# Two attention layers over 64-node graphs with gating and layer normalization

A Trainium2 kernel in Tile, and a series of changes to it. Each change is traced through the code, then its result is given.

Phase A takes pairs of 128-row tiles through the graph attention layer: `hidden`, `gate` and `value` are seven-product block multiplications on the tensor engine, and `attend` runs 33 steps per tile on the engine and DMA queues. Phase B takes quads of tiles through query/key attention and a fifteen-product output projection, then normalizes each row and stores it. `Beat` is a host-side clock: every product advances it, and `beat.at` and `beat.start` place the other work at fixed times, which fixes the issue order under `tc.manual_schedule()`. The SBUF areas `zone`, `places` and `qk` and the per-side buffers are reused by hand, so a read must be issued before the write that replaces its data. Pool tags such as `dense` and `y` hand out slots that return only after the last use of the earlier tile.

## The inputs

The reference program's inputs, by name, type and shape:

~~~text
x: float32 [128, 64, 768]
adj: bool [128, 64, 64]
L0_gnn_W: float32 [12, 768, 64]
L0_gnn_b: float32 [64]
L0_gnn_w_src: float32 [12, 64, 1]
L0_gnn_w_dst: float32 [12, 64, 1]
L0_gnn_H_w: float32 [768, 768]
L0_gnn_H_b: float32 [768]
L1_gnn_Wq: float32 [768, 768]
L1_gnn_bq: float32 [768]
L1_gnn_Wk: float32 [768, 768]
L1_gnn_bk: float32 [768]
L1_gnn_Wv: float32 [768, 768]
L1_gnn_bv: float32 [768]
L1_gnn_Wf: float32 [768, 768]
L1_gnn_bf: float32 [768]
~~~

## The kernel

This version passes the check below. Parts that the changes do not touch are left out, as marked.

~~~python
import heapq
import math
from contextlib import ExitStack
import concourse.bass as bass
import concourse.tile as tile
from concourse import mybir
from concourse._compat import with_exitstack
from concourse.masks import make_identity
F32 = mybir.dt.float32
U8 = mybir.dt.uint8
U16 = mybir.dt.uint16
AF = mybir.ActivationFunctionType
ALU = mybir.AluOpType
AX = mybir.AxisListType
PSUM = bass.MemoryType.PSUM
DRAM = bass.MemoryType.DRAM
P = 128
N = 64
D = 768
KC = D // P
KH = KC // 2
HALF = D // 2
THIRD = D // 3
H0, E0 = 12, 64
H1, E1 = 6, 128
BANK = 512
EP = E0 + 2
LEAKY = 0.2
EPS = 1e-5
NEG = -float(2**60)
X11, X12, X21, X22, S1, S2, S3, S4 = range(8)
W11, W21, W22, T1, T2, T3, N4 = range(7)
TURNS = (
# ... lines 34 to 41 left out
FIFTEEN = (
# ... lines 43 to 58 left out
W_SUMS = (
# ... lines 60 to 75 left out
NEGATED = (0, 4)
X_SUMS = (
    ("3", "A0", "A2", ALU.subtract),
    ("12", "3", "A3", ALU.add),
    ("2", "A5", "A4", ALU.subtract),
    ("11", "2", "3", ALU.subtract),
    ("14", "A0", "A3", ALU.add),
    ("7", "A1", "A3", ALU.add),
    ("0", "A1", "A4", ALU.add),
    ("10", "0", "A5", ALU.subtract),
    ("5", "A0", "A1", ALU.subtract),
    ("1", "10", "A2", ALU.subtract),
    ("6", "A3", "A4", ALU.subtract),
)
SLOTS = {
    "A0": 0, "5": 0, "A1": 1, "A2": 2, "A3": 12, "A4": 13, "6": 13, "A5": 14,
    "3": 3, "12": 4, "2": 5, "11": 6, "14": 7, "7": 8, "0": 9, "10": 10, "1": 11,
}
FREED = {"A2": "A2", "A5": "A5", "A3": "A3", "5": "A0", "A1": "A1", "6": "A4"}
KEYS = (
# ... lines 96 to 100 left out
    (
        8.84, 11.28, 14.38, 9.75, 18.17, 20.20, 20.41, 20.64, 15.67, 19.33, 20.97,
        23.32, 23.59, 24.62, 24.84, 25.90, 27.54, 29.20, 29.91, 32.56, 33.08, 33.50,
        34.21, 34.61, 35.85, 36.16, 36.25, 36.88, 38.23, 14.62, 20.58, 21.55, 5.31,
    ),
)
FIRST_KEYS = (
    (
        (
            7.30, 8.42, 11.50, 8.19, 12.19, 14.50, 14.76, 14.89, 11.54, 17.99, 15.15,
            15.17, 15.52, 18.41, 19.39, 21.69, 23.72, 26.15, 26.31, 27.17, 27.75, 28.71,
            29.26, 30.33, 33.18, 34.13, 35.27, 35.86, 39.11, 15.41, 21.02, 22.80, 9.19,
        ),
        (
            8.80, 9.00, 13.78, 11.92, 12.01, 15.72, 15.83, 15.87, 13.82, 23.32, 19.70,
            20.58, 21.10, 23.37, 24.39, 24.67, 27.57, 29.73, 30.19, 32.26, 32.47, 32.59,
            33.08, 33.10, 34.28, 35.83, 36.62, 36.84, 39.74, 14.57, 15.41, 22.26, 5.31,
        ),
    ),
    (
        (
            7.11, 7.74, 9.44, 11.47, 13.51, 13.72, 14.07, 14.80, 16.89, 20.73, 14.98,
            16.33, 17.32, 18.31, 18.71, 20.99, 23.30, 25.33, 26.19, 26.22, 27.77, 27.77,
            28.33, 28.46, 28.97, 30.32, 34.83, 35.25, 39.50, 14.82, 25.50, 27.55, 9.19,
        ),
        (
            9.59, 9.73, 12.30, 13.34, 15.30, 17.56, 18.57, 18.68, 19.34, 24.26, 19.97,
            20.09, 21.15, 22.78, 23.21, 23.90, 26.80, 29.76, 30.49, 31.63, 32.60, 32.89,
            33.74, 34.77, 35.36, 36.41, 36.90, 37.00, 38.50, 16.23, 18.47, 20.43, 5.31,
        ),
    ),
)
SUMS = (42.40, 42.75, 43.18)
X_BLOCKS = (14.97, 20.25, 20.39)
MASKS = 7.19
FIRST_X_BLOCKS = {1: (2.01, 18.22, 19.86), 2: (17.02, 30.55, 37.15)}
GATE_SUMS = (4.29, 5.74, 7.17, 10.09)
ONE_MORE, VALUE_SUMS = 7.66, 21.30
class Beat:
    def __init__(self):
        self.now, self.events, self.issued = 0, [], 0
    def at(self, time, work, order=0):
        heapq.heappush(self.events, (time, order, self.issued, work))
        self.issued += 1
    def soon(self, work):
        self.at(self.now + 1.6, work)
    def start(self, line, after=0):
        self.issued += 1
        order = self.issued
        def step(time):
            wait = next(line, None)
            if wait is not None:
                self.at(time + wait, lambda: step(time + wait), order)
        time = self.now + after + 0.7
        self.at(time, lambda: step(time), order)
    def product(self, emit, then, length=1):
        emit()
        self.at(self.now + 1.5 * length, then)
        self.tick(length)
    def tick(self, length=1):
        while self.events and self.events[0][0] < self.now + length:
            heapq.heappop(self.events)[-1]()
        self.now += length
    def until(self, there):
        while not there():
            self.tick()
    def drain(self):
        while self.events:
            self.tick()
@with_exitstack
# ... lines 171 to 191 left out
):
# ... lines 193 to 197 left out
    const = ctx.enter_context(tc.tile_pool(name="const", bufs=1))
    dram = ctx.enter_context(tc.tile_pool(name="dram", bufs=1, space=DRAM))
    tiny = ctx.enter_context(tc.tile_pool(name="tiny", bufs=3))
    def sb(pool, shape, tag, name, bufs=None, dtype=F32):
        return pool.tile(shape, dtype, tag=tag, name=name, bufs=bufs)
    ident = const.tile([P, P], F32, name="ident")
    make_identity(nc, ident)
    power = const.tile([P, 1], F32, name="power")
    nc.vector.memset(power, -0.5)
    three = const.tile([P, 1], F32, name="three")
    nc.vector.memset(three, 3.0)
    bv_sb = const.tile([P, KC], F32, name="bv_sb")
    bq_sb = const.tile([P, H1], F32, name="bq_sb")
    bk_sb = const.tile([P, H1], F32, name="bk_sb")
    places = [const.tile([P, 7, KH, HALF], F32, name=f"w_{i}") for i in range(3)]
    place = {"w0": 0, "h_w": 1, "wv": 2, "wq": 0, "wk": 1, "wf": 2}
    def prepared(w, name, engine):
        t = places[place[name]]
        blocks = w.rearrange("(k c p) (m n) -> k m p c n", k=2, p=P, m=2)
        for at, k, m in ((W11, 0, 0), (T3, 0, 1), (W22, 1, 1), (W21, 1, 0)):
            nc.sync.dma_start(t[:, at], blocks[k, m])
            yield t
        yield from sums_of_weights(engine, t)
    def sums_of_weights(engine, t):
        engine.tensor_tensor(t[:, T1], t[:, T3], t[:, W11], ALU.subtract)
        yield 1
        engine.tensor_tensor(t[:, T2], t[:, W22], t[:, T1], ALU.subtract)
        yield 1
        engine.tensor_tensor(t[:, T3], t[:, W22], t[:, T3], ALU.subtract)
        yield 1
        engine.tensor_tensor(t[:, N4], t[:, W21], t[:, T2], ALU.subtract)
    def thirds(w, name, engine, gap, blocks):
        t = fifteen(name)
        for k in range(3):
            for m in range(3):
                to = t[:, 3 * k + m]
                if len(blocks.shape) == 6:
                    to = to.rearrange("p c (r e) -> p c r e", r=2)
                    for c in range(2):
                        nc.sync.dma_start(to[:, c], blocks[k, m][:, c])
                        yield gap
                else:
                    nc.sync.dma_start(to, blocks[k, m])
                    yield gap
        ready[f"{name}_raw"] = t
        yield 3
        while not ready.get(f"{name}_used", True):
            yield 1
        for to, a, b, op in W_SUMS:
            if engine is nc.vector:
                plus(t[:, to], t[:, a], t[:, b], op)
            else:
                engine.tensor_tensor(t[:, to], t[:, a], t[:, b], op)
            yield gap
        for to in NEGATED:
            nc.scalar.mul(t[:, to], t[:, to], -1.0)
            yield gap
        ready[f"{name}_sb"] = t
    def fifteen(name):
        t = places[place[name]].rearrange("p a b c -> p (a b c)")[:, 0 : 15 * 2 * THIRD]
        return t.rearrange("p (a c n) -> p a c n", a=15, c=2)
    def by_head(w, name, engine, gap):
        yield from thirds(w, name, engine, gap, w.rearrange("(k c p) (r n e) -> k n p c r e", k=3, c=2, r=2, n=3))
    def heads(ap, n):
        return ap.rearrange("p (h e) -> p h e", h=n)
    def over_heads(ap, n):
        return ap.unsqueeze(1).to_broadcast([P, n, ap.shape[1]])
    def per_head(ap, k):
        return ap.unsqueeze(2).to_broadcast([P, ap.shape[1], k])
    def halves(ap):
        return ap.bitcast(U16).rearrange("p (n k) -> p k n", k=2)
    def by_halves(ap):
        return ap.bitcast(U16).rearrange("p (k n) -> p k n", k=2)
    def plus(to, a, b, op=ALU.add):
        nc.vector.scalar_tensor_tensor(to, a, 1.0, b, ALU.mult, op)
    def row(w, name, pool):
        t = pool.tile([P, w.shape[0]], F32, name=name)
        nc.sync.dma_start(t, w.partition_broadcast(P))
        return t
    def sums_of_tokens(engine, s, b11, b12, b21, b22):
        if engine is nc.vector:
            plus(s[:, 0], b21, b22)
            plus(s[:, 1], s[:, 0], b11, ALU.subtract)
            yield 1
            plus(s[:, 2], b11, b21, ALU.subtract)
            plus(s[:, 3], b12, s[:, 1], ALU.subtract)
        else:
            engine.tensor_tensor(s[:, 0], b21, b22, ALU.add)
            engine.tensor_tensor(s[:, 1], s[:, 0], b11, ALU.subtract)
            yield 1
            engine.tensor_tensor(s[:, 2], b11, b21, ALU.subtract)
            engine.tensor_tensor(s[:, 3], b12, s[:, 1], ALU.subtract)
    def by_token(name, blocks, w, reads):
# ... lines 291 to 307 left out
    def variance_to_scale(y, eps, name):
        stats = tiny.tile([P, 2, nc.vector.BN_STATS_DIM], F32, tag="stats", name=f"st_{name}")
        for i in range(2):
            nc.vector.bn_stats(stats[:, i, :], y[:, i * HALF : (i + 1) * HALF])
        mv = tiny.tile([P, nc.vector.BN_AGGR_DIM], F32, tag="mv", name=f"mv_{name}")
        nc.vector.bn_aggr(mv, stats.rearrange("p a b -> p (a b)"))
        rs = tiny.tile([P, 2], F32, tag="rs", name=f"rs_{name}")
# ... lines 315 to 319 left out
    x1_there = [dram.tile([P, D], F32, name=f"x1_there_{t}") for t in range(n_tiles)]
    v_there = [dram.tile([P, D], F32, name=f"v_there_{t}") for t in range(n_tiles)]
    ops_there = [dram.tile([P, 2, 2, KC, P], F32, name=f"ops_there_{q}") for q in range(n_quads)]
    zone = const.tile([P, 15 * 2 * 2 * P], F32, name="zone")
    qk = const.tile([P, 2, 3, 4 * P], F32, name="qk")
    def in_zone(at, *shape):
        size = math.prod(shape)
        letters = " ".join("abc"[: len(shape)])
        sizes = dict(zip("abc", shape))
        return zone[:, at : at + size].rearrange(f"p ({letters}) -> p {letters}", **sizes)
    ready, dense = {}, []
    quads = {q: {"q": q} for q in range(n_quads)}
    def operand(name):
        return in_zone(SLOTS[name] * BANK, 2, 2, P)
    def load_third(q, name):
        m, k = divmod(int(name[1]), 3)
        t = operand(name)
        for i in range(2):
            nc.sync.dma_start(t[:, :, i, :], ops_there[q][:, i, m, 2 * k : 2 * k + 2, :])
        quads[q].setdefault("raw", set()).add(name)
    def sums_of_quad(q):
        there, made = quads[q].setdefault("raw", set()), set()
        for name, a, b, op in X_SUMS:
            while name in ("5", "6") and "raw_used" not in ready or not all(n in there or n in made for n in (a, b)):
                yield 0.5
            to, a, b = (operand(n).rearrange("p a b c -> p (a b c)") for n in (name, a, b))
            nc.gpsimd.tensor_tensor(to, a, b, op)
            made.add(name)
            yield 0.5
        quads[q]["operands"] = True
    def queries(q, r):
        by_feature(f"q_{q}_{r}_", ready["wq_sb"], r, bq_sb, qk[:, 0])
    def keys(q, r, then=None):
        by_feature(f"k_{q}_{r}_", ready["wk_sb"], r, bk_sb, qk[:, 1], then)
    def plain(name, w, r, b_sb, to_all):
        for m in (1, 0):
            for n in range(3):
                ps = sb(dense[0], [P, BANK], "dense", f"{name}{n}_{m}")[:, 0 : 2 * P]
                bias = b_sb[:, 3 * r + n : 3 * r + n + 1]
                part_of = to_all[:, n, m * 2 * P : (m + 1) * 2 * P]
                for k in range(3):
                    def emit():
                        for c in range(2):
                            nc.tensor.matmul(
                                ps,
                                lhsT=w[:, 3 * k + n, c, r * P : (r + 1) * P],
                                rhs=operand(f"A{3 * m + k}")[:, c].rearrange("p i t -> p (i t)"),
                                start=(k == 0 and c == 0),
                                stop=(k == 2 and c == 1),
                            )
                    def read(ps=ps, part_of=part_of, bias=bias):
                        nc.scalar.activation(part_of, ps, AF.Identity, bias=bias)
                    beat.product(emit, read if k == 2 else (lambda: None), 4 / 9)
    def by_feature(name, w, r, b_sb, to_all, then=None):
        sums, seen = {}, set()
        for at, xb, wb, to in FIFTEEN:
            begun = at in sums
            if not begun:
                sums[at] = sb(dense[0], [P, BANK], "dense", f"{name}{at}")[:, 0 : 2 * P]
            ps = sums[at]
            def emit():
                for c in range(2):
                    nc.tensor.matmul(
                        ps,
                        lhsT=w[:, wb, c, r * P : (r + 1) * P],
                        rhs=operand(xb)[:, c].rearrange("p i t -> p (i t)"),
                        start=(c == 0 and not begun),
                        stop=(c == 1),
                        skip_group_check=True,
                    )
            def read(ps=ps, to=to):
                for sign, b in to:
                    m, n = divmod(b, 3)
                    part_of = to_all[:, n, m * 2 * P : (m + 1) * 2 * P]
                    if b in seen:
                        nc.vector.tensor_tensor(part_of, part_of, ps, ALU.add if sign > 0 else ALU.subtract)
                    else:
                        seen.add(b)
                        bias = b_sb[:, 3 * r + n : 3 * r + n + 1]
                        nc.scalar.activation(part_of, ps, AF.Identity, bias=bias, scale=float(sign))
            beat.product(emit, read, 2 / 3)
            if then and xb in FREED:
                then(FREED[xb])
    def phase_a(pa, ps_a, dst_pool):
        def x_blocks(p):
            t = in_zone(6 * D if p == 1 else 0, KC, 2, P)
            nc.sync.dma_start(t, xT[:, p])
            b = [t[:, 0:KH, 0], t[:, KH:KC, 0], t[:, 0:KH, 1], t[:, KH:KC, 1]]
            s = x1_sums if p == 1 else in_zone(2 * D, 4, KH, P)
            blocks[p] = b + [s[:, i] for i in range(4)]
            yield
            yield from sums_of_tokens(nc.gpsimd if p else nc.vector, s, *b)
        def now(line, steps):
            for _ in range(steps):
                t = next(line, None)
            return t
        x1_sums = pa.tile([P, 4, KH, P], F32, name="x1_sums")
# ... lines 417 to 425 left out
        def row_at(w, i):
            t = shared[:, i * D : (i + 1) * D]
            nc.sync.dma_start(t, w.partition_broadcast(P))
            return t
# ... lines 430 to 432 left out
        for time in GATE_SUMS:
            beat.at(time, lambda: next(h_w_line, None))
        w_src_sb = row_at(w_src, 1)
        h_b_sb = row_at(h_b, 2)
        b0_sb = row(b0, "b0_sb", pa)
        beat.at(ONE_MORE, lambda: nc.vector.tensor_scalar(b0_sb, b0_sb, 1.0, None, ALU.add))
        less_one = const.tile([P, 1], F32, name="less_one")
        nc.vector.memset(less_one, -1.0)
        wv_line = prepared(wv, "wv", nc.gpsimd)
        wv_sb = now(wv_line, 4)
        for i in range(4):
            beat.at(VALUE_SUMS + i, lambda: next(wv_line, None))
        for to, vector in ((bv_sb, bv), (bq_sb, bq), (bk_sb, bk)):
            nc.sync.dma_start(to, vector.rearrange("(c p) -> p c", p=P))
        th_d, bc_e, xg_parts, elu_turned, gates, mixes = (
            [pa.tile([P, D], F32, name=f"{n}_{i}") if n != "th_d" or i else None for i in range(2)]
# ... lines 449 to 451 left out
        h_of_tile = [pa.tile([P, H0, EP], F32, name=f"h_{i}") for i in range(3)]
        hx_of = [pa.tile([P, 6, EP], F32, name=f"hx_{i}") for i in range(2)]
        def part(name):
            return sb(pa, [P, HALF], "part", name, 8)
        def tiles_of(p):
            return 4 * (p // 2) + p % 2, 4 * (p // 2) + p % 2 + 2
        def hidden(p, A, B):
            u = {}
            def h_of(S, m):
                return S["h"][:, 6 * m : 6 * m + 6, 0:E0]
            def th_of(S, m):
                return heads(S["th"][:, m * HALF : (m + 1) * HALF], 6)
            def half_done(S, m):
                beat.soon(lambda: nc.scalar.activation(th_of(S, m), h_of(S, m), AF.Tanh))
            def p1(ps):
                u[1] = part(f"h1_{p}")
                nc.scalar.copy(u[1], ps)
            def p6(ps):
                u[2] = part(f"h2_{p}")
                nc.vector.tensor_tensor(u[2], u[1], ps, ALU.add)
            def p2(ps):
                nc.scalar.copy(h_of(A, 0), heads(ps, 6))
                nc.scalar.activation(th_of(A, 0), heads(ps, 6), AF.Tanh)
            def p5(ps):
                u[3] = part(f"h3_{p}")
                nc.vector.tensor_tensor(u[3], u[1], ps, ALU.add)
            def p7(ps):
                nc.vector.tensor_tensor(h_of(B, 1), heads(u[3], 6), heads(ps, 6), ALU.add)
                half_done(B, 1)
            def p4(ps):
                nc.vector.tensor_tensor(h_of(B, 0), heads(u[1], 6), heads(ps, 6), ALU.add)
                nc.scalar.activation(th_of(B, 0), h_of(B, 0), AF.Tanh)
            def p3(ps):
                nc.vector.tensor_tensor(h_of(A, 1), heads(u[2], 6), heads(ps, 6), ALU.add)
                nc.scalar.activation(th_of(A, 1), h_of(A, 1), AF.Tanh)
            by_token(f"h_{p}_", blocks[p], w0_sb, dict(P1=p1, P2=p2, P3=p3, P4=p4, P5=p5, P6=p6, P7=p7))
        def gate(p, A, B):
            u = {}
            def g_of(S, m):
                return S["g"][:, m * HALF : (m + 1) * HALF]
            def p1(ps):
                u[1] = part(f"g1_{p}")
                nc.vector.tensor_tensor(u[1], h_b_sb[:, HALF:D], ps, ALU.add)
                u[4] = part(f"g4_{p}")
                nc.vector.tensor_tensor(u[4], h_b_sb[:, 0:HALF], ps, ALU.add)
            def p6(ps):
                u[2] = part(f"g2_{p}")
                nc.vector.tensor_tensor(u[2], u[1], ps, ALU.add)
            def p2(ps):
                nc.vector.tensor_tensor(g_of(A, 0), h_b_sb[:, 0:HALF], ps, ALU.add)
            def p5(ps):
                u[3] = part(f"g3_{p}")
                nc.vector.tensor_tensor(u[3], u[1], ps, ALU.add)
            def p7(ps):
                nc.vector.tensor_tensor(g_of(B, 1), u[3], ps, ALU.add)
            def p4(ps):
                nc.vector.tensor_tensor(g_of(B, 0), u[4], ps, ALU.add)
            def p3(ps):
                nc.vector.tensor_tensor(g_of(A, 1), u[2], ps, ALU.add)
            by_token(f"g_{p}_", blocks[p], h_w_sb, dict(P1=p1, P2=p2, P3=p3, P4=p4, P5=p5, P6=p6, P7=p7))
        def value(p):
            A, B = tiles_of(p)
            u = {}
            def kept(t, m, name):
                r = part(name)
                to = v_there[t][:, m * HALF : (m + 1) * HALF]
                beat.soon(lambda: nc.sync.dma_start(to, r))
                return r
            def p1(ps):
                u[1] = part(f"v1_{p}")
                nc.scalar.copy(u[1], ps)
            def p6(ps):
                u[2] = part(f"v2_{p}")
                nc.vector.tensor_tensor(u[2], u[1], ps, ALU.add)
            def p2(ps):
                nc.scalar.copy(kept(A, 0, f"v11_{p}"), ps)
            def p5(ps):
                u[3] = part(f"v3_{p}")
                nc.vector.tensor_tensor(u[3], u[1], ps, ALU.add)
            def p7(ps):
                nc.vector.tensor_tensor(kept(B, 1, f"v22_{p}"), u[3], ps, ALU.add)
            def p4(ps):
                nc.vector.tensor_tensor(kept(B, 0, f"v21_{p}"), u[1], ps, ALU.add)
            def p3(ps):
                nc.vector.tensor_tensor(kept(A, 1, f"v12_{p}"), u[2], ps, ALU.add)
            by_token(f"v_{p}_", x1_blocks.pop(p), wv_sb, dict(P1=p1, P2=p2, P3=p3, P4=p4, P5=p5, P6=p6, P7=p7))
        def attend(S, begin):
# ... lines 539 to 542 left out
            m = tiny.tile([P, 2, H0], F32, tag="m0", name=f"m0_{t}")
# ... lines 544 to 547 left out
            def rows_in():
                nc.sync.dma_start(xs, x[t * P : (t + 1) * P, :])
            def tanh_of_gate():
                nc.scalar.activation(g, g, AF.Tanh, scale=0.5)
            def rest_of_gate():
                nc.scalar.activation(xg, g, AF.Identity, bias=three, scale=-1.0)
            def rest_of_x():
                nc.gpsimd.tensor_scalar(xs, xs, 1.0, None, ALU.add)
                nc.gpsimd.tensor_tensor(xg, xg, xs, ALU.mult)
            def targets():
                nc.gpsimd.tensor_tensor(bc, th, w_dst_sb, ALU.mult)
            def target_sums():
                S["dst"] = tiny.tile([P, H0], F32, tag="dst", name=f"dst_{t}")
                nc.vector.tensor_reduce(S["dst"], heads(bc, H0), AX.X, ALU.add)
            def spread():
                there = sb(dst_pool, [P, H0], "dst", f"there_{t}", 4)
                nc.sync.dma_start(there, S["dst"])
                for b in range(2):
                    rows = slice(b * N, (b + 1) * N)
                    nc.sync.dma_start(
                        bc[rows, :],
                        there[rows, :].rearrange("j h -> (j h)").partition_broadcast(N),
                    )
            def sources():
                nc.gpsimd.tensor_tensor(th, th, w_src_sb, ALU.mult)
            def source_sums():
                nc.vector.tensor_scalar(mask, S["a8"], 1.0, -NEG, ALU.subtract, ALU.mult)
                nc.vector.tensor_reduce(src, heads(th, H0), AX.X, ALU.add)
            def masked():
                nc.vector.tensor_tensor(
                    dh, bc.rearrange("p (j h) -> p h j", h=H0), over_heads(mask, H0), ALU.add
                )
            def greatest():
                nc.vector.tensor_reduce(m[:, 0], dh, AX.X, ALU.max)
            def shifts():
                nc.vector.tensor_tensor(m[:, 1], m[:, 0], src, ALU.add)
                nc.vector.tensor_tensor(top, m[:, 0], src, ALU.add)
                nc.vector.scalar_tensor_tensor(m[:, 1], top, LEAKY, m[:, 1], ALU.mult, ALU.max)
                nc.vector.tensor_tensor(less, src, m[:, 1], ALU.subtract)
                nc.vector.scalar_tensor_tensor(low, src, LEAKY, m[:, 1], ALU.mult, ALU.subtract)
            def biased():
                nc.gpsimd.memset(h[:, :, E0 : E0 + 1], 1.0)
                nc.gpsimd.tensor_tensor(h[:, :, 0:E0], h[:, :, 0:E0], over_heads(b0_sb, H0), ALU.add)
            def beside():
                hp = h.rearrange("p (c r) e -> p r c e", r=2)
                nc.sync.dma_start(hx[0:N, :, 0 : E0 + 1], hp[N:P, 0, :, 0 : E0 + 1])
                nc.sync.dma_start(hx[N:P, :, 0 : E0 + 1], hp[0:N, 1, :, 0 : E0 + 1])
            def lesser():
                nc.vector.scalar_tensor_tensor(eh, dh, LEAKY, per_head(low, N), ALU.mult, ALU.add)
            def shifted():
                plus(dh, dh, per_head(less, N))
            def greater():
                plus(d, d, e, ALU.max)
            def exponential():
                nc.scalar.activation(d, d, AF.Exp)
            def part_weights():
                nc.scalar.copy(by_halves(e), halves(d))
            def turn_weights():
                to = d.bitcast(U16).rearrange("p (g t) -> p g t", t=P)
                nc.sync.dma_start_transpose(to, e.bitcast(U16))
            def weights():
                nc.scalar.copy(halves(e), by_halves(d))
# ... lines 610 to 622 left out
            def divided():
                f_ps = f_all.rearrange("p (r n) -> p r n", r=2)[:, :, 0 : 6 * EP]
                f_ps = f_ps.rearrange("p r (c e) -> p r c e", c=6)
                r = tiny.tile([P, 2, 6, 1], F32, tag="r0", name=f"r0_{t}")
                nc.vector.reciprocal(r, f_ps[:, :, :, E0 : E0 + 1])
                nc.vector.tensor_tensor(
                    f.rearrange("p (c r e) -> p r c e", r=2, c=6),
                    f_ps[:, :, :, 0:E0],
                    r.to_broadcast([P, 2, 6, E0]),
                    ALU.mult,
                )
            def below():
                nc.scalar.activation(elu, f, AF.Exp, bias=less_one)
            def unit():
                nc.vector.scalar_tensor_tensor(f, elu, 1.0, f, ALU.min, ALU.max)
            def gated():
                nc.vector.scalar_tensor_tensor(f, g, 1.0, f, ALU.add, ALU.mult)
            def summed():
                plus(f, f, xg)
            def measured():
                S["scale"] = variance_to_scale(f, 4.0 * EPS, f"0_{t}")
                S["rs"] = next(S["scale"])
            def power_of():
                next(S["scale"], None)
            def normal():
                rs = S["rs"]
                nc.scalar.activation(f, f, AF.Identity, bias=rs[:, 1:2], scale=rs[:, 0:1])
            def part_rows():
                nc.sync.dma_start(x1_there[t], f)
                nc.scalar.copy(by_halves(parts), halves(f))
            def turn_rows():
                to = turned.bitcast(U16).rearrange("p (g t) -> p g t", t=P)
                nc.sync.dma_start_transpose(to, parts.bitcast(U16))
            def rows():
                to = x1_at(p)[:, 2 * side : 2 * side + 2].rearrange("p k c t -> p (k c t)")
                nc.scalar.copy(halves(to), by_halves(turned))
            steps = [
                targets, target_sums, spread, sources, source_sums, masked, greatest, shifts, biased,
                beside, lesser, shifted, greater, exponential, part_weights, turn_weights, weights,
                means, divided, below, unit, gated, summed, measured, power_of, normal, part_rows,
                turn_rows, rows, tanh_of_gate, rest_of_gate, rest_of_x, rows_in,
            ]
            for step, key in zip(steps, (FIRST_KEYS[p] if p < 2 else KEYS)[side]):
                beat.at(begin + key, step)
        def sums_of_pair(p, begin):
            xo, so = x1_at(p), x1_sums
            b = [xo[:, i] for i in range(4)]
            x1_blocks[p] = b + [so[:, i] for i in range(4)]
            def first():
                plus(so[:, 0], b[2], b[3])
                plus(so[:, 1], so[:, 0], b[0], ALU.subtract)
            def last():
                nc.gpsimd.tensor_tensor(so[:, 2], b[0], b[2], ALU.subtract)
                nc.gpsimd.tensor_tensor(so[:, 3], b[1], so[:, 1], ALU.subtract)
            def away():
                there = ops_there[p // 2][:, p % 2].rearrange("p m c t -> p (m c) t")
                nc.sync.dma_start(there, xo.rearrange("p k c t -> p (k c) t"))
            for work, key in zip((first, last, away), SUMS):
                beat.at(begin + key, work)
        x1_blocks = {}
        x1_even = pa.tile([P, 4, KH, P], F32, name="x1_even")
        x1_last = pa.tile([P, 4, KH, P], F32, name="x1_last")
        def x1_at(p):
            if p + 1 == n_pairs:
                return x1_last
            return in_zone(6 * D, 4, KH, P) if p % 2 else x1_even
        f_all = ps_a.tile([P, 2 * BANK], F32, name="f_all")
        def masks(p, A, B, begin):
            a8 = sb(pa, [P, 2, N], "a8", f"a8_{p}", 2, U8)
            beat.at(begin + MASKS, lambda: nc.sync.dma_start(a8, adj[:, p // 2, p % 2 : p % 2 + 3 : 2, :]))
            for i, S in enumerate((A, B)):
                at = i * BANK + 6 * EP
                parts = [f_all[:, at : at + N]]
                parts += [f_all[:, at + N + k * H0 : at + N + (k + 1) * H0] for k in range(4)]
                S["aside"], S["a8"] = parts, a8[:, i]
        def first_blocks():
            for k in (3, 4, 5, 0, 1, 2):
                load_third(0, f"A{k}")
                yield 8 if k == 5 else 0.5
        period = 3 * len(TURNS)
        for p in range(n_pairs):
            ta, tb = tiles_of(p)
            A = {"t": ta, "p": p, "side": 0}
            B = {"t": tb, "p": p, "side": 1}
            begin = p * period
            for side, S in enumerate((A, B)):
                S.update(h=h_of_tile[(2 * p + side) % 3], th=th_d[side], g=gates[side])
            masks(p, A, B, begin)
            for S in (A, B):
                attend(S, begin)
            sums_of_pair(p, begin)
            if p + 1 < n_pairs:
                line = x_blocks(p + 1)
                for key in [k - begin for k in FIRST_X_BLOCKS.get(p + 1, ())] or X_BLOCKS:
                    beat.at(begin + key, lambda line=line: next(line, None))
            beat.until(lambda: beat.now == begin)
            if p + 1 == n_pairs:
                ready["wq_used"] = ready["wk_used"] = False
                beat.start(first_blocks(), 4)
                beat.start(by_head(wq, "wq", nc.gpsimd, 0.3), 7)
                beat.start(by_head(wk, "wk", nc.vector, 0.5), 18)
                beat.start(sums_of_quad(0), 21)
            hidden(p, A, B)
            gate(p, A, B)
            blocks.pop(p)
            if p > 1:
                value(p - 2)
        raw = quads[0].setdefault("raw", set())
        beat.until(lambda: "wq_raw" in ready and len(raw) == 6)
        plain("q_0_0_", ready["wq_raw"], 0, bq_sb, qk[:, 0])
        ready["wq_used"] = True
        value(n_pairs - 2)
        beat.until(lambda: "wk_raw" in ready)
        plain("k_0_0_", ready["wk_raw"], 0, bk_sb, qk[:, 1])
        ready["wk_used"] = ready["raw_used"] = True
        beat.until(lambda: beat.now > begin + SUMS[1])
        value(n_pairs - 1)
        beat.drain()
    blocks = {}
    with (
        tc.tile_pool(name="pa", bufs=1) as pa,
        tc.tile_pool(name="ps_a", bufs=1, space=PSUM) as ps_a,
        tc.tile_pool(name="dense_a", bufs=6, space=PSUM) as dense_a,
        tc.tile_pool(name="dst_there", bufs=1, space=DRAM) as dst_pool,
        tc.manual_schedule(),
# ... lines 748 to 750 left out
    def phase_b(pb, ps_b):
        bf_sb = row(bf, "bf_sb", pb)
        wf_sb = fifteen("wf")
        def last_matrix():
# ... lines 755 to 760 left out
            for m in range(3):
                last_bias(m)
                yield 1
            ready["bias"] = bf_sb
            for to, a, b, op in W_SUMS:
                nc.gpsimd.tensor_tensor(wf_sb[:, to], wf_sb[:, a], wf_sb[:, b], op)
                yield 2
            for to in NEGATED:
                nc.scalar.mul(wf_sb[:, to], wf_sb[:, to], -1.0)
                yield 2
        def last_bias(m):
            ps = sb(dense[0], [P, BANK], "dense", f"bias_ps_{m}")[:, 0:THIRD]
            for i in range(H1):
                k, c = i % 3, i // 3
# ... lines 775 to 784 left out
        def load(Q):
            q = Q["q"]
            a8 = sb(pb, [P, 4, N], "a8", f"a8b_{q}", 2, U8)
            nc.sync.dma_start(a8, adj[:, q])
            bias = sb(pb, [P, 4, N], "bias", f"biasb_{q}", 2)
            nc.vector.tensor_scalar(bias, a8, 1.0, -NEG, ALU.subtract, ALU.mult)
            Q["bias"] = bias
        def load_values(Q):
            q = Q["q"]
            Q["v"] = {}
            for r in range(2):
                for h in range(2):
                    v = sb(pb, [P, 2, HALF], "v", f"v_{q}_{r}_{h}", 4)
                    for i in range(2):
                        there = v_there[4 * q + 2 * h + i].rearrange("(b j) n -> j b n", b=2)
                        nc.sync.dma_start(v[i * N : (i + 1) * N], there[:, :, r * HALF : (r + 1) * HALF])
                    Q["v"][r, h] = v
        def slab(Q, r):
# ... lines 803 to 826 left out
            m = tiny.tile([P, 12], F32, tag="m1", name=f"m1_{q}_{r}")
# ... lines 828 to 833 left out
            d = tiny.tile([P, 12], F32, tag="d1", name=f"d1_{q}_{r}")
            nc.vector.tensor_reduce(d, s3, AX.X, ALU.add)
            rd = tiny.tile([P, 12], F32, tag="r1", name=f"r1_{q}_{r}")
# ... lines 837 to 876 left out
            for h in range(2):
# ... lines 878 to 898 left out
                yield 1
            if r == 1 and q + 1 < n_quads:
                load_values(quads[q + 1])
            yield 3
            for h in range(2):
                of = (s_flat, t_flat)[h].bitcast(U16).rearrange("p (k i n t) -> p i n t k", k=2, i=2, n=3)
                for i in range(2):
                    to = Q["c"][i][:, r, :, h].bitcast(U16).rearrange("p n (t k) -> p n t k", k=2)
                    nc.scalar.copy(to, of[:, i])
                    yield 1
            if r == 1:
                Q["done"] = True
        def operands(Q, i):
            while not Q.get("done"):
                yield 1
            c = Q["c"][i]
            A = [c[:, :, k, m] for m in range(2) for k in range(3)]
            q = Q["q"]
            last = q + 1 == n_quads and i == 1
            at = {(n_quads - 2, 1): 0, (n_quads - 1, 1): 11 * 2 * P}.get((q, i))
            s = in_zone(at, 11, 2, P) if at is not None else sb(pb, [P, 11, 2, P], "sc", f"sc_{Q['q']}_{i}", 1)
            of = Q["ob", i] = {f"A{k}": a for k, a in enumerate(A)}
            for k, (name, a, b, op) in enumerate(X_SUMS):
                of[name] = s[:, k]
                if last:
                    nc.gpsimd.tensor_tensor(s[:, k], of[a], of[b], op)
                else:
                    plus(s[:, k], of[a], of[b], op)
                yield 1
        def rows_of(Q, i):
            q = Q["q"]
            apart = (q, i) == (n_quads - 1, 0)
            while "bias" not in ready or q and not apart and not all(quads[q - 1].get(("out", 0 if q + 1 == n_quads else i, k)) for k in range(2)):
                yield 1
            for k in range(2):
                t = 4 * q + 2 * k + i
                y = in_zone(22 * 2 * P + k * D, D) if apart else sb(pb, [P, D], "y", f"y_{t}", 4)
                nc.sync.dma_start(y, x1_there[t])
                Q["y", i, k] = y
            yield 2
            for k in range(2):
                y = Q["y", i, k]
                nc.gpsimd.tensor_tensor(y, y, bf_sb, ALU.add)
                yield 1
        def output(Q, i):
            q, of = Q["q"], Q["ob", i]
            y = [Q["y", i, k] for k in range(2)]
            sums = {}
            left = [sum(b // 3 == k for *_, to in FIFTEEN for _, b in to) for k in range(2)]
            for at, xb, wb, to in FIFTEEN:
                beat.until(lambda: xb in of)
                begun = at in sums
                if not begun:
                    sums[at] = sb(dense[0], [P, BANK], "dense", f"o_{q}_{i}_{at}")[:, 0:THIRD]
                ps = sums[at]
                def emit():
                    for c in range(2):
                        nc.tensor.matmul(
                            ps,
                            lhsT=of[xb][:, c, :],
                            rhs=wf_sb[:, wb, c, :],
                            start=(c == 0 and not begun),
                            stop=(c == 1),
                            skip_group_check=True,
                        )
                def read(ps=ps, to=to):
                    for sign, b in to:
                        k, n = divmod(b, 3)
                        part_of = y[k][:, n * THIRD : (n + 1) * THIRD]
                        nc.vector.tensor_tensor(part_of, part_of, ps, ALU.add if sign > 0 else ALU.subtract)
                        left[k] -= 1
                        if not left[k]:
                            beat.start(normed(y[k], 4 * q + 2 * k + i), 0)
                beat.product(emit, read, 2 / 3)
        def normed(y, t):
            scale = variance_to_scale(y, EPS, f"1_{t}")
            rs = next(scale)
            yield 1
            next(scale, None)
            yield 4
            nc.scalar.activation(y, y, AF.Identity, bias=rs[:, 1:2], scale=rs[:, 0:1])
            yield 1
            nc.sync.dma_start(out[t * P : (t + 1) * P, :], y)
            quads[t // 4]["out", t % 2, t % 4 // 2] = True
        Q, before = quads[0], None
        load(Q)
        load_values(Q)
        def give(i):
            beat.until(lambda: ("ob", i) in before)
            output(before, i)
        for q in range(n_quads):
            final = q + 1 == n_quads
            if q:
                queries(q, 0)
                keys(q, 0)
            else:
                beat.until(lambda: "operands" in Q and "wq_sb" in ready)
            beat.start(slab(Q, 0), 0.25)
            if before:
                beat.start(rows_of(before, 0))
                beat.start(operands(before, 0))
            queries(q, 1)
            if not final:
                if before:
                    give(0)
                beat.start(sums_of_quad(q + 1), 4)
            if before:
                beat.start(rows_of(before, 1))
                beat.start(operands(before, 1), 6 if final else 0)
            beat.until(lambda: "wk_sb" in ready)
            keys(q, 1, None if final else (lambda name: load_third(q + 1, name)))
            beat.start(slab(Q, 1), 0.25)
            if final:
                beat.start(rows_of(Q, 0))
                give(0)
                beat.start(rows_of(Q, 1))
                beat.start(operands(Q, 0), 1)
                beat.start(operands(Q, 1), 6)
            if before:
                give(1)
            before, Q = Q, quads.get(q + 1)
        give(0)
        give(1)
        beat.drain()
    with (
        tc.tile_pool(name="pb", bufs=1, reuse_waits="tile") as pb,
        tc.tile_pool(name="ps_b", bufs=1, space=PSUM, reuse_waits="tile") as ps_b,
        tc.tile_pool(name="dense_b", bufs=5, space=PSUM, reuse_waits="tile") as dense_b,
        tc.manual_schedule(),
    ):
        dense[:] = [dense_b]
        phase_b(pb, ps_b)
def kernel(**inputs):
    import numpy as np
    import concourse.bacc as bacc
    from concourse.bass_utils import run_bass_kernel_spmd
    def of(name, shape=None):
        a = np.asarray(inputs[name])
        return a if shape is None else a.reshape(shape)
    tokens = of("x").shape[0] * N
    quads = tokens // P // 4
    arrays = {
        "x": of("x", (tokens, D)),
        "xT": of("x", (quads, 2, 2, P, KC, P)).transpose(5, 0, 2, 4, 1, 3).reshape(P, 2 * quads, KC, 2, P),
        "adj": of("adj").reshape(quads, 4, P, N).transpose(2, 0, 1, 3),
        "w0": of("L0_gnn_W").transpose(1, 0, 2).reshape(D, D),
        "b0": of("L0_gnn_b"),
# ... lines 1046 to 1048 left out
        "h_b": of("L0_gnn_H_b"),
        "wq": of("L1_gnn_Wq"),
        "bq": of("L1_gnn_bq"),
        "wk": of("L1_gnn_Wk"),
        "bk": of("L1_gnn_bk"),
        "wv": of("L1_gnn_Wv"),
# ... lines 1055 to 1060 left out
    args = [
        nc.dram_tensor(k, v.shape, mybir.dt.from_np(v.dtype), kind="ExternalInput").ap()
        for k, v in arrays.items()
    ]
    args.append(nc.dram_tensor("out", (tokens, D), F32, kind="ExternalOutput").ap())
# ... lines 1066 to 1070 left out
~~~

## The check

Each version is built for the chip and then run in the instruction-level simulator with its race detector on. The run must end, and the outputs must be finite and agree with the reference within bounds. A version can fail by a data race (a PSUM bank conflict among them), a semaphore race, a deadlock, NaN or inf, wrong values, a read of memory that it has not written, or a refusal by the build. The simulator fills memory that was never written with NaN and refuses most reads of bytes that still belong to an earlier tile. Tile gives a tile its slot at its first write; tiles of one tag take their slots in the order in which the code first writes them, while other ready work may be reordered; a deadlock over slots is found when the kernel is built.

## Change 1, to the kernel above

~~~diff
--- before.py
+++ after.py
@@ -352,8 +352,8 @@
     def keys(q, r, then=None):
         by_feature(f"k_{q}_{r}_", ready["wk_sb"], r, bk_sb, qk[:, 1], then)
     def plain(name, w, r, b_sb, to_all):
-        for m in (1, 0):
-            for n in range(3):
+        for n in range(3):
+            for m in range(2):
                 ps = sb(dense[0], [P, BANK], "dense", f"{name}{n}_{m}")[:, 0 : 2 * P]
                 bias = b_sb[:, 3 * r + n : 3 * r + n + 1]
                 part_of = to_all[:, n, m * 2 * P : (m + 1) * 2 * P]
@@ -696,9 +696,9 @@
                 parts += [f_all[:, at + N + k * H0 : at + N + (k + 1) * H0] for k in range(4)]
                 S["aside"], S["a8"] = parts, a8[:, i]
         def first_blocks():
-            for k in (3, 4, 5, 0, 1, 2):
-                load_third(0, f"A{k}")
-                yield 8 if k == 5 else 0.5
+            for name in ("A0", "A1", "A2", "A3", "A4", "A5"):
+                load_third(0, name)
+                yield 0.5
         period = 3 * len(TURNS)
         for p in range(n_pairs):
             ta, tb = tiles_of(p)
@@ -718,9 +718,9 @@
             beat.until(lambda: beat.now == begin)
             if p + 1 == n_pairs:
                 ready["wq_used"] = ready["wk_used"] = False
-                beat.start(first_blocks(), 4)
-                beat.start(by_head(wq, "wq", nc.gpsimd, 0.3), 7)
-                beat.start(by_head(wk, "wk", nc.vector, 0.5), 18)
+                beat.start(first_blocks(), 14)
+                beat.start(by_head(wq, "wq", nc.gpsimd, 0.4), 7)
+                beat.start(by_head(wk, "wk", nc.vector, 0.4), 14)
                 beat.start(sums_of_quad(0), 21)
             hidden(p, A, B)
             gate(p, A, B)
@@ -927,12 +927,11 @@
                 yield 1
         def rows_of(Q, i):
             q = Q["q"]
-            apart = (q, i) == (n_quads - 1, 0)
-            while "bias" not in ready or q and not apart and not all(quads[q - 1].get(("out", 0 if q + 1 == n_quads else i, k)) for k in range(2)):
+            while "bias" not in ready or q and not all(quads[q - 1].get(("out", i, k)) for k in range(2)):
                 yield 1
             for k in range(2):
                 t = 4 * q + 2 * k + i
-                y = in_zone(22 * 2 * P + k * D, D) if apart else sb(pb, [P, D], "y", f"y_{t}", 4)
+                y = sb(pb, [P, D], "y", f"y_{t}", 4)
                 nc.sync.dma_start(y, x1_there[t])
                 Q["y", i, k] = y
             yield 2
@@ -1009,14 +1008,14 @@
             keys(q, 1, None if final else (lambda name: load_third(q + 1, name)))
             beat.start(slab(Q, 1), 0.25)
             if final:
+                give(0)
                 beat.start(rows_of(Q, 0))
-                give(0)
-                beat.start(rows_of(Q, 1))
                 beat.start(operands(Q, 0), 1)
                 beat.start(operands(Q, 1), 6)
             if before:
                 give(1)
             before, Q = Q, quads.get(q + 1)
+        beat.start(rows_of(before, 1))
         give(0)
         give(1)
         beat.drain()
~~~

This reorders `plain`'s loops, shifts the `first_blocks`, `wq` and `wk` loads, puts every `rows_of` tile under tag `y`, waits on the matching `out`, and starts the last quad's `rows_of` later. Two things are to be checked: whether `A0` to `A2` and `wk` are loaded after `gate`'s last reads of the same bytes, and whether each `y` load follows the stores that free its slot.

`hidden` and `gate` of the last pair emit seven one-beat products each, the last of them at `begin + 13`. They read `blocks[p]`, whose input part lies in `zone[0:1536]`, and `gate` reads `places[1]`, which `wk` shares with `h_w`. `beat.start` adds 0.7, so `first_blocks(), 14` issues `A0` to `A5` at 14.7 to 17.2, and `wk` issues its first load at 14.7. The `wq` loads still begin at 7.7, after `hidden`'s last product at 6. Every load follows the reads it displaces, and `plain` starts at `begin + 21` with six names in `raw`.

Tag `y` has four slots, two per side. `rows_of` polls for both `("out", i, k)` flags of the previous quad, and `normed` sets a flag right after issuing the store, so two slots are being released when two tiles ask. For the last quad, the last of side 0's flags comes 6.7 beats after `give(0)` ends, just behind the poll of `rows_of` at 6.7, and its loads go out at 7.7. The ten beats of `give(1)` cover this, so `output` finds `Q["y", 0, k]`. Side 1 is loaded during the next ten beats in the same way.

Verdict: it passes the check.

Result: the version passed the check.

## Change 2, to the kernel above

~~~diff
--- before.py
+++ after.py
@@ -352,8 +352,8 @@
     def keys(q, r, then=None):
         by_feature(f"k_{q}_{r}_", ready["wk_sb"], r, bk_sb, qk[:, 1], then)
     def plain(name, w, r, b_sb, to_all):
-        for m in (1, 0):
-            for n in range(3):
+        for n in range(3):
+            for m in range(2):
                 ps = sb(dense[0], [P, BANK], "dense", f"{name}{n}_{m}")[:, 0 : 2 * P]
                 bias = b_sb[:, 3 * r + n : 3 * r + n + 1]
                 part_of = to_all[:, n, m * 2 * P : (m + 1) * 2 * P]
@@ -932,7 +932,7 @@
                 yield 1
             for k in range(2):
                 t = 4 * q + 2 * k + i
-                y = in_zone(22 * 2 * P + k * D, D) if apart else sb(pb, [P, D], "y", f"y_{t}", 4)
+                y = sb(pb, [P, D], "y", f"y_{t}", 4)
                 nc.sync.dma_start(y, x1_there[t])
                 Q["y", i, k] = y
             yield 2
~~~

This swaps the loop order in `plain` and takes the last quad's side-0 rows from tag `y` instead of `zone`, leaving the `apart` exemption from waiting. Two things are to be checked: whether the matmuls in `plain` find all `A` operands loaded in the new order, and whether the stores that free the reused `y` slots precede the `apart` loads in issue order.

`beat.until(lambda: "wq_raw" in ready and len(raw) == 6)` stands in front of the first `plain`, and `load_third` adds a name as it issues its load. Both halves are therefore loaded whichever `m` comes first, and each `(n, m)` still has its own `dense` tile and `qk` slice. The new loop order holds.

Tag `y` has four slots. In the last round, `rows_of(before, 0)` and `rows_of(before, 1)` have loaded four rows of quad `n_quads - 2` before `keys(q, 1)` ends. Then `beat.start(rows_of(Q, 0))` is called ahead of `give(0)`. With `apart` its loop does not wait, so its load is issued 0.7 beat later, when `output` has emitted at most two products and no store of that quad exists.

That load is now the first write of a fifth `y` tile. Each slot is freed by a store that `normed` issues later on `nc.sync`, behind the load: the load waits for a slot, and the store waits for the load. Side 1 of the last quad also lacks slots, since it waits on side 0's flags and not on side 1's, but it starts after `give(0)`.

Verdict: it deadlocks.

Result: the version deadlocked.

~~~text
DeadlockException: Deadlock detected!
Tile y_60_18918 (needed by I-18919, InstDMACopy from kernel.py::936) is waiting for a slot of tag 'y' of pool 'pb' (bufs=4); all of that tag's slots are held by y_56_18704, y_57_18815, y_58_18706, y_59_18817.
If the tiles on a line above must be live at the same time, raise bufs= for their tag or give some of them another tag.
  line 1066, in kernel: with tile.TileContext(nc) as tc:
~~~

## Change 3, to the kernel above

~~~diff
--- before.py
+++ after.py
@@ -119,14 +119,14 @@
     ),
     (
         (
-            7.11, 7.74, 9.44, 11.47, 13.51, 13.72, 14.07, 14.80, 16.89, 20.73, 14.98,
-            16.33, 17.32, 18.31, 18.71, 20.99, 23.30, 25.33, 26.19, 26.22, 27.77, 27.77,
-            28.33, 28.46, 28.97, 30.32, 34.83, 35.25, 39.50, 14.82, 25.50, 27.55, 9.19,
+            7.11, 7.74, 9.44, 9.68, 12.05, 13.37, 13.72, 14.45, 15.55, 16.60, 14.98,
+            16.33, 17.32, 18.31, 18.71, 20.99, 22.84, 24.63, 25.49, 25.52, 27.07, 27.77,
+            28.41, 28.46, 29.02, 30.18, 35.05, 35.47, 39.71, 14.91, 25.50, 27.55, 14.56,
         ),
         (
-            9.59, 9.73, 12.30, 13.34, 15.30, 17.56, 18.57, 18.68, 19.34, 24.26, 19.97,
-            20.09, 21.15, 22.78, 23.21, 23.90, 26.80, 29.76, 30.49, 31.63, 32.60, 32.89,
-            33.74, 34.77, 35.36, 36.41, 36.90, 37.00, 38.50, 16.23, 18.47, 20.43, 5.31,
+            9.59, 9.73, 12.30, 13.64, 14.05, 17.45, 18.46, 18.57, 19.07, 23.37, 19.31,
+            19.43, 20.91, 22.54, 22.97, 23.74, 26.64, 29.53, 29.65, 31.40, 32.37, 32.66,
+            33.51, 34.17, 34.95, 36.42, 36.72, 36.82, 38.32, 16.23, 18.47, 20.43, 5.31,
         ),
     ),
 )
~~~

This changes the times at which the second pair's `attend` steps are issued on both sides, including `sources`, `biased`, `beside` and `rows_in`. Two things are to be checked: whether every step still follows the step that produces its input, such as `rows_in` before `rest_of_x`, and whether no buffer is rewritten before the first pair's last read of it, such as `hx` by `beside`.

Pair 1 begins at 21. On side 0, `rows_in` at 14.56 precedes `rest_of_x` at 27.55; it moves later inside its own interval, so `xs` is held for less time. `targets` 7.11 precedes `sources` 9.68, `source_sums` 12.05, `masked` 13.37 and `shifts` 14.45, which feeds `lesser` at 14.98. `biased` 15.55 and `beside` 16.60 precede `means` 24.63. `summed` 28.41 still precedes `measured` 28.46, and `rows` 39.71 precedes `SUMS[0]`, 42.40. Side 1 keeps the same order: `sources` 13.64, `source_sums` 14.05, `masked` 17.45, `beside` 23.37, `means` 29.53.

The first pair's `means` read `hx` at 26.15 and 29.73; `beside` writes it at 37.60 and 44.37. `biased` on side 0 writes `h_2`, which pair 0 never holds, and on side 1 writes `h_0` at 40.07, after `means` at 26.15. `shifted` last reads the per-head columns at 20.58, before `source_sums` at 33.05. `weights` last reads `d` at 27.57, before `masked` at 34.37. `part_rows` last reads `f` at 36.62, before `divided` at 46.49. Every rewrite comes after the last read.

Verdict: it passes the check.

Result: the version passed the check.

## Change 4, to the kernel above

~~~diff
--- before.py
+++ after.py
@@ -696,9 +696,9 @@
                 parts += [f_all[:, at + N + k * H0 : at + N + (k + 1) * H0] for k in range(4)]
                 S["aside"], S["a8"] = parts, a8[:, i]
         def first_blocks():
-            for k in (3, 4, 5, 0, 1, 2):
-                load_third(0, f"A{k}")
-                yield 8 if k == 5 else 0.5
+            for name in ("A0", "A1", "A2", "A3", "A4", "A5"):
+                load_third(0, name)
+                yield 0.5
         period = 3 * len(TURNS)
         for p in range(n_pairs):
             ta, tb = tiles_of(p)
~~~

This makes `first_blocks` load `A0` to `A5` in order, half a beat apart, dropping the eight-beat pause before `A0`. Two things are to be checked: whether all six names are in `raw` before `plain` reads its operands, and whether the loads of `A0` to `A2` into `zone` are issued after the last `hidden` and `gate` matmuls that read `blocks` there.

`first_blocks` starts with `after` 4, to which `beat.start` adds 0.7. Its six loads now go out at `begin + 4.7`, 5.2, 5.7, 6.2, 6.7 and 7.2. `plain` waits for `len(raw) == 6` and cannot start before `value(p - 2)` ends at `begin + 21`, so all six names are there.

`SLOTS` puts `A0`, `A1` and `A2` in slots 0 to 2, which are `zone[0:1536]`. For the last pair `x_blocks` placed its input at `in_zone(0, KC, 2, P)`, 6 * 2 * 128 = 1536 columns: the same bytes. The first four entries of `blocks[p]` are views of it. `hidden` emits its products at `begin` to `begin + 6` and `gate` at `begin + 7` to `begin + 13`, and only then comes `blocks.pop(p)`.

By `begin + 5.7` the three loads have replaced the whole input with operands of quad 0. Dependencies follow the issue order, so the matmuls emitted afterwards wait for the loads and read the new data without a race. All of `gate` for the last pair mixes foreign tokens with the intact sums, so its two tiles come out wrong.

Verdict: it gives wrong values.

Result: the version gave wrong values.

~~~text
output 0 (128, 64, 768): relative error 5.334e-02 (under 2e-2 is asked for); farthest at (126, 7, 69): 1.4789711236953735 for -1.6175105571746826
~~~

## Change 5, to the kernel above

~~~diff
--- before.py
+++ after.py
@@ -352,8 +352,8 @@
     def keys(q, r, then=None):
         by_feature(f"k_{q}_{r}_", ready["wk_sb"], r, bk_sb, qk[:, 1], then)
     def plain(name, w, r, b_sb, to_all):
-        for m in (1, 0):
-            for n in range(3):
+        for n in range(3):
+            for m in range(2):
                 ps = sb(dense[0], [P, BANK], "dense", f"{name}{n}_{m}")[:, 0 : 2 * P]
                 bias = b_sb[:, 3 * r + n : 3 * r + n + 1]
                 part_of = to_all[:, n, m * 2 * P : (m + 1) * 2 * P]
~~~

This makes `plain` loop over `n` outside and `m` inside, with `m` ascending, instead of `m` descending outside. Two things are to be checked: whether all six `A` operands are loaded before the first matmul whichever half comes first, and whether each `dense` tile's accumulation group is closed and read into its own `qk` slice before its slot is reused.

In the last pair `first_blocks` issues `A3`, `A4`, `A5` at `begin + 4.7` to 5.7 and `A0`, `A1`, `A2` at 13.7 to 14.7. `hidden`, `gate` and `value(p - 2)` occupy the clock until `begin + 21`, and `beat.until(...)` then asks for `len(raw) == 6`. The first matmul of `plain` is issued after all six loads and waits for their data, whichever half it reads.

Each `(n, m)` takes one `dense` tile of 512 fp32 columns. Its six matmuls follow one another on that tile, with `start` at `k == 0 and c == 0` and `stop` at `k == 2 and c == 1`. The Trainium skill, page "PSUM — Partial Sum Buffer", says that a starting matmul clears written bits within its own 2 KiB bank, and each tile fills one bank.

`read` is queued 2/3 beat after the third emission, 14/9 beats after the tile's first. The pool has six slots, and tiles come 4/3 beat apart here and a beat apart in the `value` that follows, so reuse is more than six beats away. `read` binds `ps` and `part_of` as defaults, and the six `(n, m)` slices of `qk` are disjoint, so their order does not matter.

Verdict: it passes the check.

Result: the version passed the check.

## Change 6, to the kernel above

~~~diff
--- before.py
+++ after.py
@@ -107,14 +107,14 @@
 FIRST_KEYS = (
     (
         (
-            7.30, 8.42, 11.50, 8.19, 12.19, 14.50, 14.76, 14.89, 11.54, 17.99, 15.15,
-            15.17, 15.52, 18.41, 19.39, 21.69, 23.72, 26.15, 26.31, 27.17, 27.75, 28.71,
-            29.26, 30.33, 33.18, 34.13, 35.27, 35.86, 39.11, 15.41, 21.02, 22.80, 9.19,
+            8.04, 8.42, 11.55, 8.19, 12.69, 14.50, 14.76, 14.90, 11.54, 18.77, 15.15,
+            15.17, 15.52, 18.16, 19.39, 21.69, 23.31, 25.96, 26.12, 27.36, 27.56, 28.52,
+            29.07, 30.14, 32.37, 34.03, 34.46, 35.05, 37.99, 15.73, 20.89, 22.80, 11.96,
         ),
         (
-            8.80, 9.00, 13.78, 11.92, 12.01, 15.72, 15.83, 15.87, 13.82, 23.32, 19.70,
-            20.58, 21.10, 23.37, 24.39, 24.67, 27.57, 29.73, 30.19, 32.26, 32.47, 32.59,
-            33.08, 33.10, 34.28, 35.83, 36.62, 36.84, 39.74, 14.57, 15.41, 22.26, 5.31,
+            9.25, 9.84, 13.78, 11.82, 11.91, 15.62, 15.83, 15.87, 13.41, 23.32, 19.53,
+            20.58, 21.08, 23.37, 24.39, 24.90, 27.57, 28.63, 29.10, 31.16, 31.37, 32.18,
+            32.76, 32.78, 33.96, 35.49, 36.78, 36.98, 39.74, 14.57, 15.41, 22.26, 8.12,
         ),
     ),
     (
~~~

This changes the times at which the first pair's `attend` steps are issued on both sides; the second pair's times stay. Two things are to be checked: whether `targets` still reads `th` after `hidden` has completed it and before `sources` rewrites it, and whether the first pair's last reads of `e`, `g` and `parts` still precede the second pair's writes to those buffers.

`hidden(0)` emits its last product at beat 6, and its readers run 1.5 beats later, at 7.5; `half_done` for side 1 adds 1.6 to the start of the tick of `p7`, at 6.6. `targets` now runs at 8.04 on side 0 and 9.25 on side 1, after both limits. `sources` rewrites `th` at 8.19 and 11.82, so the read still comes first. `target_sums`, `spread` and `masked` follow at 8.42, 11.55, 14.50 and at 9.84, 13.78, 15.62.

The weights that `weights` leaves in `e` are consumed by `means` at 25.96 and 28.63. Pair 1 begins at 21, and its `targets` writes `bc`, which shares `bc_e` with `e`, at 28.11 and 30.59. `gated` last reads `g` at 28.52 and 32.18, both earlier than the kernel's 28.71 and 32.59, while the products of `gate(1)` keep their times.

`turn_rows` last reads `parts` at 35.05 and 36.98; pair 1's `rest_of_gate` writes the shared `xg_parts` at 46.50 and 39.47. `rows` ends at 37.99 and 39.74, ahead of `SUMS[0]` at 42.40. Each last read precedes its rewrite.

Verdict: it passes the check.

Result: the version passed the check.

## Change 7, on top of change 1

~~~diff
--- before.py
+++ after.py
@@ -352,8 +352,8 @@
     def keys(q, r, then=None):
         by_feature(f"k_{q}_{r}_", ready["wk_sb"], r, bk_sb, qk[:, 1], then)
     def plain(name, w, r, b_sb, to_all):
-        for n in range(3):
-            for m in range(2):
+        for m in (1, 0):
+            for n in range(3):
                 ps = sb(dense[0], [P, BANK], "dense", f"{name}{n}_{m}")[:, 0 : 2 * P]
                 bias = b_sb[:, 3 * r + n : 3 * r + n + 1]
                 part_of = to_all[:, n, m * 2 * P : (m + 1) * 2 * P]
~~~

This restores `plain`'s loop order, with `m` running 1 then 0 outside and `n` inside, while `first_blocks` still loads `A0` to `A5` in ascending order. Two things are to be checked: whether `A3` to `A5`, loaded last, are in `zone` before the first matmuls read them, and whether each `dense` tile is read into its own `qk` slice before its slot is reused.

`first_blocks(), 14` issues `A0` to `A5` half a beat apart from `begin + 14.7`, so `A3`, `A4` and `A5` go out at 16.2, 16.7 and 17.2. The `wq` loads, 18 of them 0.4 apart from 7.7, set `wq_raw` at 14.9. The clock is with `value(p - 2)` until `begin + 21`, and then `beat.until(lambda: "wq_raw" in ready and len(raw) == 6)` stands before `plain`. The `m = 1` matmuls that now come first are issued after the loads of `A3` to `A5` and wait for their data. `A3` to `A5` lie in slots 12 to 14, which no sum writes but "6", and that one waits for `raw_used`.

Each `(m, n)` has its own `dense` tile, opened at `k == 0 and c == 0` and closed at `k == 2 and c == 1`. Its `read` is issued 14/9 beats after the tile's first product; with six slots and tiles a beat or more apart, the slot is written again at least six beats after it. `read` binds its own `ps`, `part_of` and `bias`, and `part_of` covers columns `m * 2 * P` to `(m + 1) * 2 * P` of row `n`, six disjoint slices in either order.

Verdict: it passes the check.

Result: the version passed the check.
